# A change to a kernel

A Trainium2 kernel in raw Bass. Each change is traced through the code before it is run; then its result is given, and at the end why.

## The inputs

From the reference program:

~~~python
kernel_name = 'mk_adj_resnorm_d1_adj_512_05374a'
_drawn_inputs = setup_inputs
def setup_inputs(seed: int = 0):
    np.random.seed(seed)
    _w = jnp.asarray
    def _rec_inputs():
        import jax
        import jax.numpy as jnp
        _gk = jax.random.key(seed)
        x = -0.0002928 + 1 * jax.random.normal(jax.random.fold_in(_gk, 1), (8, 2048, 512), jnp.float32)
        _w = (1.0 + jnp.arange(2048, dtype=jnp.float32)) ** -0.5
        _w = _w / _w.mean()
        _pij = jnp.clip(0.0078125 * _w[:, None] * _w[None, :], 0.0, 1.0)
        _a = jax.random.uniform(jax.random.fold_in(_gk, 2), (8, 2048, 2048)) < _pij
        adj = _a.astype(jnp.int32)
        return x, adj
    x, adj = _rec_inputs()
    def _L0_gnn_setup():
        import jax, jax.numpy as jnp
        import numpy as np
        NEG_INF = -9000000000000000.0
        ALPHA = 0.2
        key = jax.random.key(seed)
        k1, k2, k3, k4, k5 = jax.random.split(key, 5)
        B, N, F_in, F_out, H = (4, 2048, 512, 64, 8)
        x = jax.random.normal(k1, (B, N, F_in), dtype=jnp.float32)
        adj = jax.random.randint(k2, (B, N, N), 0, 2, dtype=jnp.int32)
        W = jax.random.normal(k3, (H, F_in, F_out), dtype=jnp.float32) * (1.0 / np.sqrt(F_in))
        a1 = jax.random.normal(k4, (H, F_out), dtype=jnp.float32) * (1.0 / np.sqrt(2 * F_out))
        a2 = jax.random.normal(k5, (H, F_out), dtype=jnp.float32) * (1.0 / np.sqrt(2 * F_out))
        return {'x': x, 'adj': adj, 'W': W, 'a1': a1, 'a2': a2}
    _L0_gnn_all = _L0_gnn_setup()
    _L0_gnn_in = {k: v for k, v in _L0_gnn_all.items() if k in ('W', 'a1', 'a2', )}
    del _L0_gnn_all
    return {
        "x": x,
        "adj": adj,
        "L0_gnn_W": _L0_gnn_in["W"],
        "L0_gnn_a1": _L0_gnn_in["a1"],
        "L0_gnn_a2": _L0_gnn_in["a2"],
    }
def setup_inputs(seed=0):
    import zlib
    import numpy as np
    out = dict(_drawn_inputs(seed))
    spreads = {}
    factors = {}
    for name, (base, spread) in spreads.items():
        noise = np.random.default_rng([zlib.crc32(name.encode()), seed]).standard_normal(out[name].shape)
        drawn = base * np.exp(spread * noise) if base else spread * noise
        out[name] = jnp.asarray(drawn.astype(out[name].dtype))
    for name, factor in factors.items():
        out[name] = (out[name] * factor).astype(out[name].dtype)
    return out
~~~

## The kernel

This version passes the check below. Parts that the changes do not touch are left out, as marked.

~~~python
from contextlib import ExitStack
import concourse.bass as bass
from concourse import mybir
P = 128
ALU = mybir.AluOpType
ACT = mybir.ActivationFunctionType
AX = mybir.AxisListType
F32 = mybir.dt.float32
F16 = mybir.dt.float16
BF16 = mybir.dt.bfloat16
FP8 = mybir.dt.float8e4
FP8_WIDE = mybir.dt.float8e5
U32 = mybir.dt.uint32
I32 = mybir.dt.int32
RMAX = bass.bass_isa.ReduceOp.max
SLOPE = 0.2
EPS_LN = 1e-5
SPLIT_TOP = 2.0 ** 14
TINY = 2.0 ** -80
STEEP = 2.0 ** 100
STEP_UP = 2.0 ** 15
BLK = 512
QUADS = 2
DVE_SLOTS = {1: {0: (7,), 1: ()}, 2: {0: (7,), 1: (7,)}, 3: {0: (6, 7), 1: (7,)}}
CUTS_EARLY = {0: (0, 1)}
CUTS_LATE = {0: (2, 3, 4, 5, 6, 7)}
CUTS = ((0, 1), (2,), (3,), (4,), (5,), (6,), (7,), ())
def cuts_of(k, h):
    if k == 0:
        return CUTS_EARLY.get(h, ()), CUTS_LATE.get(h, ())
    return CUTS[h], ()
def gat_kernel(nc, x, adj, W, a1, a2, out):
    B, N, F = x.shape
    H, _, O = W.shape
    O1 = O + 1
    FC = F // P
    JC = N // P
    IT = BLK // P
    KB = N // BLK
    JQ = JC // QUADS
    JH = JC // 2
    assert F == H * O == 512 and KB % 2 == 0 and H == 2 * IT == 8 and JC == IT * KB and FC == 4
    PIECES = 2 * IT
    UNITS = KB * H
    NBLK = B * KB
    TILE_UNIT = [3 * i // 2 for i in range(JC)]
    LOAD_UNIT = [max(v - 1, 0) for v in TILE_UNIT]
    XSUM_UNIT, S_UNIT, STURN_UNIT, STAT_UNIT = 24, 25, 27, 28
    H_BANKS = (7, 6, 2)
    def dve_slots(unit):
        k, h = divmod((unit - 2) % UNITS, H)
        if unit in (0, 1) or k * H + h == STAT_UNIT:
            return DVE_SLOTS[1]
        if (k and h in (2, 3)) or k * H + h in (0, STAT_UNIT + 1):
            return DVE_SLOTS[2]
        return DVE_SLOTS[3]
    FIRST = 6
    LOW = 32
    PARTS = 3
    S1_ROWS = PARTS * KB * H
    x_tiles = x.rearrange("b (c p e) f -> (b c) e p f", p=P, e=2)
    adj_tiles = adj.rearrange("b (c p e) j -> (b c) e p j", p=P, e=2)
    x_blocks = x.rearrange("b (k c p e) f -> (b k) p c (e f)", k=KB, p=P, e=2)
    out_blocks = out.rearrange("b (k c p e) f -> (b k) p c (e f)", k=KB, p=P, e=2)
    s1_rows = nc.dram_tensor("s1_rows", [(NBLK + KB) * H, BLK], F32, kind="Internal").ap()
    with ExitStack() as ctx:
        def sb(name, shape, dt):
            return ctx.enter_context(nc.sbuf_tensor(name, shape, dt))
        start = {}
        def sem(name, free=None):
            s = ctx.enter_context(nc.semaphore(name))
            start[s] = 0 if free is None else free + 1
            return s
        def at(signal, count):
            return count + start[signal]
        ps = ctx.enter_context(nc.psum_tensor("ps", [P, 8, 512], F32))
        BANK_S1 = 4
        BANK_X = 6
        BANK_MEAN = 6
        BANK_SUM = 7
        BANK_PARTS = 7
        b_both = sb("b_both", [P, JC, H, 2, O1], F16)
        b_hi, b_lo = b_both[:, :, :, 0, :], b_both[:, :, :, 1, :]
        d_hi = sb("d_hi", [P, JC, H, O1], F16)
        d_lo = sb("d_lo", [P, JC, H, O1], F16)
        maskT = [sb(f"maskT{i}", [P, JC // 2, 2 * BLK], FP8) for i in range(2)]
        m_pos = [sb(f"m_pos{i}", [P, JC // 2, 2 * BLK], FP8) for i in range(2)]
# ... lines 88 to 108 left out
        r_row = sb("r_row", [P, JC, H], F32)
        e_b = sb("e_b", [P, JC, H], F32)
        e_d = sb("e_d", [P, JC, H], F32)
        k_b = sb("k_b", [P, JC, H], F32)
        k_d = sb("k_d", [P, JC, H], F32)
        xmax = sb("xmax", [P, JC], F32)
        stat = sb("stat", [P, H + 1], F32)
        stat_all = sb("stat_all", [P, H + 1], F32)
        w_norm = sb("w_norm", [P, 1], F32)
        bound = sb("bound", [P, 1], F32)
        bound_next = sb("bound_next", [P, 1], F32)
        bound_inv = sb("bound_inv", [P, 1], F32)
        kappa = sb("kappa", [P, 1], F32)
        kappa_mean = sb("kappa_mean", [P, 1], F32)
        prod = sb("prod", [P, 512], F32)
        prod_d = sb("prod_d", [P, 512], F32)
        x_sum = sb("x_sum", [P, F], F32)
        mean_f = sb("mean_f", [P, H, O1], F32)
        mean_part = sb("mean_part", [P, H, O1], F16)
        mean_next = sb("mean_next", [P, H, O1], F16)
        mean = sb("mean", [P, H, O1], F16)
        neg_part = sb("neg_part", [P, IT, O1], F32)
        total = [sb(f"total{i}", [P, IT, O1], F32) for i in range(2)]
        den_inv = [sb(f"den_inv{i}", [P, IT], F32) for i in range(2)]
        den_scaled = [sb(f"den_scaled{i}", [P, IT], F32) for i in range(2)]
        ln_stats = sb("ln_stats", [P, IT, 6], F32)
        ln_mv = sb("ln_mv", [P, IT, 2], F32)
        ln_var = sb("ln_var", [P, IT], F32)
        minus_half = sb("minus_half", [P, IT], F32)
        ln_rstd = sb("ln_rstd", [P, IT], F32)
        ident = sb("ident", [P, P], F32)
        ones = sb("ones", [P, P], F32)
        tiny_bf = sb("tiny_bf", [P, P], BF16)
        w_loaded = sem("w_loaded")
        a_loaded = sem("a_loaded")
        adj_loaded = [sem(f"adj_loaded{i}") for i in range(2)]
        x_loaded = [sem(f"x_loaded{i}") for i in range(2)]
        first_loaded = [sem(f"first_loaded{i}") for i in range(FIRST)]
        s1_stored = sem("s1_stored")
        s1_loaded = [sem(f"s1_loaded{i}") for i in range(2)]
        out_stored = sem("out_stored", free=16)
        consts_made = sem("consts_made")
# ... lines 151 to 174 left out
        exp_made = sem("exp_made")
# ... lines 176 to 189 left out
        r_row_made = sem("r_row_made")
# ... lines 191 to 198 left out
        neg_made = sem("neg_made", free=1)
        pos_read = sem("pos_read", free=0)
        neg_read = sem("neg_read", free=1)
        unit_done = sem("unit_done", free=1)
        pos_summed = sem("pos_summed", free=1)
        total_made = sem("total_made")
        den_inverted = sem("den_inverted")
        den_made = sem("den_made")
# ... lines 207 to 212 left out
        y_normed = sem("y_normed")
        waited = {e.engine: sem(f"waited_{n}") for n, e in (("sp", nc.sync), ("pe", nc.tensor), ("act", nc.scalar),
                                                            ("dve", nc.vector), ("pool", nc.gpsimd))}
        def words(ap):
            return ap.bitcast(U32)
        def pairs(ap):
            return ap.bitcast(BF16)
        S = 2 * O1
        def slot(bank, it):
            return ps[:, bank + it // 2, it % 2 * S:(it % 2 + 1) * S]
        def slots(bank):
            return ps[:, bank:bank + 2, 0:2 * S].rearrange("p k (t l c) -> p k t c l", t=2, l=2)
        def first_x(i):
            if i % FIRST < 2:
                return x_in[i % FIRST][:]
            return m_neg[0][:].rearrange("p c i -> p (c i)").bitcast(F32)[:, (i % FIRST - 2) * F:(i % FIRST - 1) * F]
        def chunk(tile, j, i0, n):
            return tile[:, j // 2, 2 * i0 + j % 2:2 * (i0 + n):2]
        block = ctx.enter_context(nc.Block())
        @block.sync
        def _(sp):
            def load_s1(u, slot):
                sp.wait_ge(step_dve, at(step_dve, u - 1))
                sp.dma_start(s1_bc[slot][:], s1_rows[bass.ds(u, 1), :].rearrange("a n -> (a n)").partition_broadcast(P)
                             ).then_inc(s1_loaded[slot], 16)
            def load_piece(q, slot, pair, odd):
                sp.wait_ge(adj_cut, at(adj_cut, q - 1))
                sp.dma_start(adj_in[slot][:],
                             adj_tiles[bass.ds(pair, 1), odd, :, slot * JH * P:(slot + 1) * JH * P].rearrange("a p j -> (a p) j")
                             ).then_inc(adj_loaded[slot], 16)
            def turn_piece(q, slot, buf, it):
                sp.wait_ge(adj_cut, at(adj_cut, q + 1))
                sp.sem_inc(waited[sp.engine], 1)
                sp.dma_start_transpose(pairs(maskT[buf][:, slot * JH // 2:(slot + 1) * JH // 2, 2 * it * P:2 * (it + 1) * P]),
                                       pairs(adj_cut8[slot][:])).then_inc(piece_turned[slot], 16)
            def load_x(xi, slot, pair):
                sp.wait_ge(x_turned, at(x_turned, xi - 1))
                sp.wait_ge(x_maxed, at(x_maxed, xi - 1))
                sp.dma_start(x_in[slot][:], x_tiles[bass.ds(pair, 1), slot].rearrange("a p f -> (a p) f")
                             ).then_inc(x_loaded[slot], 16)
            def store_s1(n):
                sp.wait_ge(sT_copied, n + 1)
                for k in range(KB):
                    sp.dma_start(s1_rows[bass.ds((n * KB + k) * H, H), :], sT[32 * k:32 * k + H, :]
                                 ).then_inc(s1_stored, 16)
            def store_block(g, par):
                sp.wait_ge(y_normed, g + 1)
                sp.dma_start(out_blocks[bass.ds((g + NBLK) % NBLK, 1)].rearrange("a p c f -> (a p) c f"),
                             y[par][:].rearrange("p (c e) f -> p c (e f)", e=2)).then_inc(out_stored, 16)
            sp.sem_inc(out_stored, start[out_stored])
            for slot in range(2):
                sp.sem_inc(piece_turned[slot], start[piece_turned[slot]])
            for i in range(JC):
                if i >= FIRST:
# ... lines 267 to 288 left out
            with nc.Fori(0, B, engines=[sp.engine], hint_back_edge=True) as b:
                for k in range(KB):
                    g = b * KB + k
                    for h in range(H):
                        unit = k * H + h
                        u = g * H + h
                        if unit == 2:
                            with sp.If(b > 0):
                                store_block(g - 1, 1)
                        if unit == UNITS - 2:
                            sp.wait_ge(s1_stored, 16 * KB * (b + 2))
                        load_s1(u + 2, h % 2)
                        for t in range(JC):
                            if LOAD_UNIT[t] == unit == 0:
                                load_x(JC * (b + 1) + t, t % 2, ((b + 1) * (JC // 2) + t // 2) % (NBLK * IT // 2))
                        for i in cuts_of(k, h)[0] + cuts_of(k, h)[1]:
                            sp.wait_ge(neg_made, at(neg_made, H * g))
                            sp.sem_inc(waited[sp.engine], 1)
                            turn_piece(PIECES * (g + 1) + i, i % 2, (k + 1) % 2, i // 2)
                            load_piece(PIECES * (g + 1) + i + 2, i % 2,
                                       ((g + 1) * (IT // 2) + (i + 2) // 4) % (NBLK * IT // 2), (i + 2) // 2 % 2)
                        for t in range(JC):
                            if LOAD_UNIT[t] == unit > 0:
                                load_x(JC * (b + 1) + t, t % 2, ((b + 1) * (JC // 2) + t // 2) % (NBLK * IT // 2))
                        if unit == STURN_UNIT + 1:
                            store_s1(b + 1)
                        if h == 5:
                            if k:
                                store_block(g - 1, (k - 1) % 2)
            store_block(NBLK - 1, 1)
            sp.wait_ge(out_stored, at(out_stored, 16 * NBLK))
            for slot in range(2):
                sp.wait_ge(adj_loaded[slot], 16 * ((NBLK + 1) * IT + 1))
                sp.wait_ge(piece_turned[slot], at(piece_turned[slot], 16 * (NBLK + 1) * IT))
                sp.wait_ge(x_loaded[slot], 16 * NBLK * IT // 2)
                sp.wait_ge(s1_loaded[slot], 16 * (B * UNITS // 2 + 1))
        @block.tensor
        def _(pe):
            def turn_x(xi, tile, loaded, nth, slot):
                pe.wait_ge(xT_copied, at(xT_copied, xi - 1))
                pe.wait_ge(loaded, 16 * (nth + 1))
                for fc in range(FC):
                    mm = pe.transpose(ps[:, BANK_X + slot, fc * P:(fc + 1) * P],
                                      tile[:, fc * P:(fc + 1) * P], ident[:])
                mm.then_inc(x_turned, 1)
            def turn_x_sum(n):
                if type(n) is int:
                    pe.wait_ge(x_added, at(x_added, JC))
                else:
                    pe.wait_ge(x_summed, 16 * JC * n)
                pe.wait_ge(xT_copied, at(xT_copied, JC * (n + 1)))
                for fc in range(FC):
                    mm = pe.matmul(ps[:, BANK_SUM, fc:fc + 1], x_sum[:, fc * P:(fc + 1) * P], ones[:, 0:1],
                                   start=True, stop=True)
                mm.then_inc(x_sum_turned, 1)
            def sum_scores(n):
                pe.wait_ge(xT_copied, at(xT_copied, JC * (n + 1)))
                for fc in range(FC):
                    for k in range(KB):
                        mm = pe.matmul(ps[32 * k:32 * (k + 1), BANK_X, :], wa[:, fc, :], xT[:, fc, k * BLK:(k + 1) * BLK],
                                       start=(fc == 0), stop=(fc == FC - 1))
                mm.then_inc(sT_summed, 1)
            def turn_s1(n):
                pe.wait_ge(s1_cut, 4 * (n + 1))
                for t in range(IT):
                    mm = pe.matmul(ps[0:S1_ROWS, BANK_PARTS, t * P:(t + 1) * P],
                                   s1_parts[:, t, :, :, :].rearrange("p a k h -> p (a k h)"), ident_bf[:], start=True, stop=True)
                mm.then_inc(s1_turned, 1)
            def spread_s1(unit):
                pe.matmul(ps[:, BANK_S1 + unit % 2, :], s1_pick[:, unit:unit + 1].to_broadcast([S1_ROWS, P]), s1_T[:],
                          start=True, stop=True).then_inc(s1_spread, 1)
            def turn_scores(n):
                pe.wait_ge(sT_copied, n + 1)
                pe.wait_ge(x_sum_spread, n + 1)
                for t in range(IT):
                    mm = pe.transpose(ps[:, BANK_X + 1, t * P:(t + 1) * P], sT[:, t * P:(t + 1) * P], ident[:])
                mm.then_inc(s_turned, 1)
            def mean_h(n):
                pe.wait_ge(x_sum_spread, n + 1)
                for fc in range(FC):
                    mm = pe.matmul(ps[:, BANK_MEAN, :], prod[:, fc * P:(fc + 1) * P], W_sb[:, fc, :],
                                   start=(fc == 0), stop=(fc == FC - 1))
                mm.then_inc(h_mean_summed, 1)
# ... lines 372 to 392 left out
            with nc.Fori(0, B, engines=[pe.engine], hint_back_edge=True) as b:
                for jc in range(JC):
# ... lines 395 to 398 left out
                    if jc == 2:
                        pe.wait_ge(neg_read, at(neg_read, b * UNITS - 1))
                    if jc >= 3:
                        pe.wait_ge(hi_d_made, b * JC + jc - 2)
# ... lines 403 to 406 left out
                for k in range(KB):
                    g = b * KB + k
                    for h in range(H):
# ... lines 410 to 412 left out
                        if unit == 0:
                            pe.wait_ge(mean_made, b + 1)
                            pe.wait_ge(lo_made, at(lo_made, 2 * JC * b + JC - 1))
                            pe.sem_inc(waited[pe.engine], 1)
                        pe.wait_ge(pos_read, at(pos_read, u))
                        pe.sem_inc(waited[pe.engine], 1)
                        for qd in range(QUADS):
                            pe.wait_ge(pos_made, at(pos_made, QUADS * u + qd + 1))
                            pe.sem_inc(waited[pe.engine], 1)
                            if unit == 0 and qd:
                                pe.wait_ge(lo_made, at(lo_made, 2 * JC * (b + 1) - 7))
                                pe.sem_inc(waited[pe.engine], 1)
                            for it in range(IT):
                                acc = slot(0, it)
                                for j in range(qd * JQ, (qd + 1) * JQ):
                                    if unit == 0 and it == 0 and j >= JC - 3:
                                        pe.wait_ge(lo_made, at(lo_made, 2 * JC * b + 2 * j + 1))
                                        pe.sem_inc(waited[pe.engine], 1)
                                    mask = chunk(m_pos[hp], j, it * P, P).bitcast(FP8_WIDE)
                                    mm = pe.matmul(acc, mask, b_both[:, j, h, :, :], start=(j == 0 and it % 2 == 0),
# ... lines 433 to 453 left out
                        pe.wait_ge(neg_made, at(neg_made, u + 1))
                        pe.sem_inc(waited[pe.engine], 1)
                        pe.wait_ge(neg_read, at(neg_read, u - 1))
                        pe.sem_inc(waited[pe.engine], 1)
                        for it in range(IT):
                            acc = ps[:, 2 + hp, it * O1:(it + 1) * O1]
# ... lines 460 to 465 left out
        def _(act):
            def cut_piece(q, slot, nth):
                act.wait_ge(adj_loaded[slot], 16 * (nth + 1))
                act.sem_inc(waited[act.engine], 1)
                act.wait_ge(piece_turned[slot], at(piece_turned[slot], 16 * nth))
                act.sem_inc(waited[act.engine], 1)
                nc.scalar.activation(adj_cut8[slot][:], adj_in[slot][:], ACT.Relu, scale=STEEP, saturate=False
                                     ).then_inc(adj_cut, 1)
            def copy_xT(xi, slot, col):
                act.wait_ge(x_turned, at(x_turned, xi + 1))
                bank = ps[:, BANK_X + slot, :].rearrange("p (c n) -> p c n", c=FC)
                nc.scalar.activation(xT[:, :, col:col + P], bank, ACT.Copy).then_inc(xT_copied, 1)
            def copy_s1(n):
                act.wait_ge(s1_turned, n + 1)
                nc.scalar.activation(s1_T[:], ps[0:S1_ROWS, BANK_PARTS, :], ACT.Copy).then_inc(s1_T_copied, 1)
            def copy_scores(n):
                act.wait_ge(sT_summed, n + 1)
                nc.scalar.activation(sT[:], ps[:, BANK_X, :], ACT.Copy).then_inc(sT_copied, 1)
            def exponentials(n):
                act.wait_ge(s_rel_made, n + 1)
                nc.scalar.activation(e_b[:], s2_rel[:], ACT.Exp)
                nc.scalar.activation(e_d[:], s2_rel[:], ACT.Exp, scale=SLOPE)
                nc.scalar.activation(r_next[:], r_in[:], ACT.Exp, scale=SLOPE - 1.0).then_inc(exp_made, 1)
            def compare(u, h, unit):
                act.wait_ge(s1_spread, u + 1)
                act.sem_inc(waited[act.engine], 1)
                act.wait_ge(neg_made, at(neg_made, u - 1))
                act.sem_inc(waited[act.engine], 1)
                act.wait_ge(pos_summed, at(pos_summed, u - 1))
                act.sem_inc(waited[act.engine], 1)
                for qd in range(QUADS):
                    for c in range(JQ):
# ... lines 498 to 518 left out
            with nc.Fori(0, B, engines=[act.engine], hint_back_edge=True) as b:
                for k in range(KB):
                    g = b * KB + k
                    for h in range(H):
# ... lines 523 to 530 left out
                        if unit == STURN_UNIT:
                            copy_scores(b + 1)
                        if unit == STAT_UNIT + 2:
                            copy_s1(b + 1)
                        if unit < UNITS - 1:
                            compare(u + 1, (h + 1) % H, unit + 1)
                        else:
                            exponentials(b + 1)
                            with act.If(b < B - 1):
                                act.wait_ge(s2_turned, b + 2)
                                act.sem_inc(waited[act.engine], 1)
                                compare(u + 1, 0, 0)
                        for i in late:
                            cut_piece(PIECES * (g + 1) + i, i % 2, (g + 1) * IT + i // 2)
        @block.vector
        def _(dve):
            V = nc.vector
            def max_x(tile, loaded, nth, col):
                dve.wait_ge(loaded, 16 * (nth + 1))
                V.tensor_reduce(xmax[:, col:col + 1], tile, AX.X, ALU.max,
                                apply_absolute_value=True).then_inc(x_maxed, 1)
            def take_pos(u, h):
                hp = h % 2
                dve.wait_ge(pos_summed, at(pos_summed, u + 1))
                dve.wait_ge(att_made, at(att_made, u - 1))
                dve.sem_inc(waited[dve.engine], 1)
                V.tensor_reduce(total[hp][:], slots(0), AX.X, ALU.add).then_inc(pos_read, 1)
            def take_neg(u, h, it0):
                hp = h % 2
                r = r_row[:, it0:it0 + IT, h:h + 1].to_broadcast([P, IT, O1])
                dve.wait_ge(unit_done, at(unit_done, u + 1))
                neg = ps[:, 2 + hp, 0:IT * O1].rearrange("p (t c) -> p t c", t=IT)
                V.tensor_tensor(neg_part[:], neg, r, ALU.mult).then_inc(neg_read, 1)
                dve.wait_ge(neg_read, at(neg_read, u + 1))
                V.tensor_tensor(total[hp][:], total[hp][:], neg_part[:], ALU.add).then_inc(total_made, 1)
                dve.wait_ge(total_made, u + 1)
                V.reciprocal(den_inv[hp][:], total[hp][:, :, O]).then_inc(den_inverted, 1)
            def ln_first_half(g, par):
                dve.wait_ge(y_made, 16 * (g + 1))
                for t in range(IT // 2):
                    V.bn_stats(ln_stats[:, t, :], y[par][:, t, :])
            def ln_statistics(g, par):
                for t in range(IT // 2, IT):
                    ins = V.bn_stats(ln_stats[:, t, :], y[par][:, t, :])
                ins.then_inc(ln_stats_made, 1)
                dve.wait_ge(ln_stats_made, g + 1)
                dve.sem_inc(waited[dve.engine], 1)
                for t in range(IT):
                    ins = V.bn_aggr(ln_mv[:, t, :], ln_stats[:, t, :])
                ins.then_inc(ln_mv_made, 1)
                dve.wait_ge(ln_mv_made, g + 1)
                V.tensor_scalar(ln_var[:], ln_mv[:, :, 1], EPS_LN, None, ALU.add).then_inc(ln_var_made, 1)
            def ln_apply(g, par):
                dve.wait_ge(ln_rstd_made, g + 1)
                for t in range(IT):
                    ins = V.tensor_scalar(y[par][:, t, :], y[par][:, t, :], ln_mv[:, t, 0:1], ln_rstd[:, t:t + 1],
                                          ALU.subtract, ALU.mult)
                ins.then_inc(y_normed, 1)
            def spread_x_sum(n):
                dve.wait_ge(x_sum_turned, n + 1)
                for fc in range(FC):
                    ins = V.tensor_scalar(prod[:, fc * P:(fc + 1) * P], ones[:], ps[:, BANK_SUM, fc:fc + 1], None,
                                          ALU.mult)
                ins.then_inc(x_sum_spread, 1)
            def score_maxima(n):
                dve.wait_ge(s_turned, n + 1)
                V.tensor_copy(s_col[:].rearrange("p (k t) s -> p t k s", t=IT),
                              ps[:, BANK_X + 1, :].rearrange("p (t k s) -> p t k s", t=IT, k=KB)[:, :, :, 0:2 * H]
                              ).then_inc(s_col_copied, 1)
                dve.wait_ge(s_col_copied, n + 1)
                dve.wait_ge(x_maxed, at(x_maxed, JC * (n + 1)))
                V.tensor_reduce(stat[:, 0:H], s_col[:, :, H:2 * H].rearrange("p j k -> p k j"), AX.X, ALU.max)
                V.tensor_reduce(stat[:, H:H + 1], xmax[:], AX.X, ALU.max).then_inc(stat_made, 1)
            def cut_s1(n):
                s1 = s_col[:].rearrange("p (k t) s -> p t k s", t=IT)[:, :, :, 0:H]
                V.tensor_copy(s1_parts[:, :, 0, :, :], s1).then_inc(s1_cut, 1)
                dve.wait_ge(s1_cut, 4 * n + 1)
                V.tensor_tensor(s1_rest[:], s1, s1_parts[:, :, 0, :, :], ALU.subtract).then_inc(s1_cut, 1)
                dve.wait_ge(s1_cut, 4 * n + 2)
                V.tensor_copy(s1_parts[:, :, 1, :, :], s1_rest[:]).then_inc(s1_cut, 1)
                dve.wait_ge(s1_cut, 4 * n + 3)
                V.tensor_tensor(s1_parts[:, :, 2, :, :], s1_rest[:], s1_parts[:, :, 1, :, :], ALU.subtract).then_inc(s1_cut, 1)
            def exponents(n):
                dve.wait_ge(stat_spread, n + 1)
                top = stat_all[:, 0:H].unsqueeze(1).to_broadcast([P, JC, H])
                V.tensor_tensor(s2_rel[:], s_col[:, :, H:2 * H], top, ALU.subtract)
                V.tensor_tensor(r_in[:], s_col[:, :, 0:H], top, ALU.add).then_inc(r_sum_made, 1)
                V.tensor_scalar(bound_next[:], stat_all[:, H:H + 1], w_norm[:, 0:1], 1e-20, ALU.mult, ALU.max
                                ).then_inc(bound_step, 1)
                dve.wait_ge(r_sum_made, n + 1)
                V.tensor_scalar(r_in[:], r_in[:], 0.0, None, ALU.max).then_inc(s_rel_made, 1)
                dve.wait_ge(bound_step, 3 * n + 1)
                V.reciprocal(bound_inv[:], bound_next[:]).then_inc(bound_step, 1)
                dve.wait_ge(bound_step, 3 * n + 2)
                V.tensor_scalar(kappa[:], bound_inv[:], SPLIT_TOP, None, ALU.mult)
                V.tensor_scalar(kappa_mean[:], bound_inv[:], SPLIT_TOP / N, None, ALU.mult
                                ).then_inc(bound_step, 1)
                dve.wait_ge(bound_step, 3 * n + 3)
            def no_edge(n):
                both = slice(0, 2 * LOW)
                dve.wait_ge(h_mean_summed, n + 1)
                V.tensor_scalar(mean_f[both, :, 0:O], ps[both, BANK_MEAN, :].rearrange("p (h o) -> p h o", h=H),
                                kappa_mean[both, 0:1], None, ALU.mult).then_inc(mean_step, 1)
                dve.wait_ge(mean_step, 2 * n + 1)
                V.tensor_copy(mean_part[both], mean_f[both]).then_inc(mean_step, 1)
                V.tensor_copy(mean_next[0:1], mean_f[0:1])
                dve.wait_ge(mean_step, 2 * n + 2)
                V.tensor_tensor(mean_next[LOW:LOW + 1], mean_f[LOW:LOW + 1], mean_part[LOW:LOW + 1], ALU.subtract
                                ).then_inc(mean_next_made, 1)
            def turn_s2(n):
                s2 = s_col[:, :, H:2 * H]
                V.tensor_scalar(s2_steep[:], s2, STEEP, None, ALU.mult)
                V.tensor_scalar(s2_neg[:], s2, -1.0, None, ALU.mult).then_inc(s2_turned, 1)
                dve.wait_ge(s2_turned, n + 1)
            def batch_start(b):
                dve.wait_ge(exp_made, b + 1)
                V.tensor_copy(r_row[:], r_next[:]).then_inc(r_row_made, 1)
                V.tensor_scalar(k_b[:], e_b[:], kappa[:, 0:1], None, ALU.mult)
                V.tensor_scalar(k_d[:], e_d[:], kappa[:, 0:1], None, ALU.mult).then_inc(k_made, 1)
                V.tensor_scalar(b_hi[:, :, :, O], e_b[:], SPLIT_TOP, None, ALU.mult)
                V.tensor_scalar(d_hi[:, :, :, O], e_d[:], SPLIT_TOP, None, ALU.mult).then_inc(den_hi_made, 1)
                dve.wait_ge(mean_next_made, b + 1)
                V.tensor_copy(mean[:], mean_next[:]).then_inc(mean_made, 1)
                dve.wait_ge(den_hi_made, b + 1)
                V.scalar_tensor_tensor(out=b_lo[:, :, :, O], in0=e_b[:], scalar=SPLIT_TOP, in1=b_hi[:, :, :, O],
                                       op0=ALU.mult, op1=ALU.subtract)
                V.scalar_tensor_tensor(out=d_lo[:, :, :, O], in0=e_d[:], scalar=SPLIT_TOP, in1=d_hi[:, :, :, O],
                                       op0=ALU.mult, op1=ALU.subtract)
                dve.wait_ge(r_row_made, b + 1)
                dve.wait_ge(k_made, b + 1)
            def split_chunk(b, jc):
                bank = ps[:, H_BANKS[jc % 3], :].rearrange("p (h o) -> p h o", h=H)
                full_b = prod[:].rearrange("p (h o) -> p h o", h=H)
                full_d = prod_d[:].rearrange("p (h o) -> p h o", h=H)
                kb = k_b[:, jc, :].unsqueeze(2).to_broadcast([P, H, O])
                kd = k_d[:, jc, :].unsqueeze(2).to_broadcast([P, H, O])
                dve.wait_ge(h_summed, b * JC + jc + 1)
                V.tensor_tensor(b_hi[:, jc, :, 0:O], bank, kb, ALU.mult)
                dve.wait_ge(lo_made, at(lo_made, 2 * JC * b + 2 * jc - 1))
                V.tensor_tensor(full_b, bank, kb, ALU.mult).then_inc(hi_b_made, 1)
                V.tensor_tensor(d_hi[:, jc, :, 0:O], bank, kd, ALU.mult)
                dve.wait_ge(lo_made, at(lo_made, 2 * JC * b + 2 * jc))
                V.tensor_tensor(full_d, bank, kd, ALU.mult).then_inc(hi_d_made, 1)
            def compare(u, h, nth, unit):
                hp = h % 2
                dve.wait_ge(neg_made, at(neg_made, u - 1))
                dve.sem_inc(waited[dve.engine], 1)
                dve.wait_ge(s1_loaded[hp], 16 * (nth + 1))
                dve.sem_inc(waited[dve.engine], 1)
                for qd, chunks in dve_slots(unit).items():
                    for c in chunks:
                        j = qd * JQ + c
                        ins = V.tensor_scalar(chunk(m_pos[hp], j, 0, BLK).bitcast(FP8_WIDE), s1_bc[hp][:], s2_neg[:, j, h:h + 1],
                                              STEP_UP, ALU.is_gt, ALU.mult, saturate=False)
                ins.then_inc(step_dve, 1)
            def make_pos(u, h, mask, qd, first_of_block=None):
                hp = h % 2
                if qd == 0:
                    if first_of_block is not None:
                        for slot in range(2):
                            dve.wait_ge(piece_turned[slot], at(piece_turned[slot], 16 * IT * (first_of_block + 1)))
                            dve.sem_inc(waited[dve.engine], 1)
                    dve.wait_ge(step_dve, at(step_dve, u + 1))
                dve.wait_ge(step_act, at(step_act, QUADS * u + qd + 1))
                js = slice(qd * JQ // 2, (qd + 1) * JQ // 2)
                V.tensor_tensor(words(m_pos[hp][:, js, :]), words(m_pos[hp][:, js, :]),
                                words(mask[:, js, :]), ALU.bitwise_and).then_inc(pos_made, 1)
            def make_neg(u, h, mask):
                hp = h % 2
                dve.wait_ge(unit_done, at(unit_done, u - 1))
                dve.wait_ge(pos_made, at(pos_made, QUADS * (u + 1)))
                V.tensor_tensor(words(m_neg[hp][:]), words(m_pos[hp][:]), words(mask[:]), ALU.bitwise_xor
                                ).then_inc(neg_made, 1)
            def make_masks(u, h, mask, first_of_block=None, before=None):
                for qd in range(QUADS):
                    make_pos(u, h, mask, qd, first_of_block)
                if before is not None:
                    take_pos(u - 1, before)
                make_neg(u, h, mask)
# ... lines 710 to 712 left out
            V.nop().then_inc(neg_made, start[neg_made])
            V.nop().then_inc(pos_read, start[pos_read])
            V.nop().then_inc(neg_read, start[neg_read])
            V.memset(tiny_bf[:], TINY).then_inc(tiny_bf_made, 1)
            dve.wait_ge(consts_made, 1)
# ... lines 718 to 721 left out
            dve.wait_ge(pick_step, 2)
            V.tensor_tensor(s1_pick[:], s1_pick[:], ident_bf[0:S1_ROWS, 2 * KB * H:3 * KB * H], ALU.add).then_inc(pick_step, 1)
            V.memset(wa[:], 0.0)
            V.memset(mean_f[:], SPLIT_TOP)
            V.memset(mean_next[:], 0.0).then_inc(setup_step, 1)
            for i in range(JC):
# ... lines 728 to 731 left out
                if 4 <= i < 8:
                    fc = i - 4
                    ins = V.scalar_tensor_tensor(out=y[0][:, fc, :], in0=W_sb[:, fc, :], scalar=-1.0, in1=W_sb[:, fc, :],
                                                 op0=ALU.mult, op1=ALU.max)
                    if fc == FC - 1:
                        ins.then_inc(w_abs_made, 1)
                if i >= 8:
                    n, fc = divmod(i - 8, FC)
                    done = 1 + 2 * (i - 8)
                    dve.wait_ge(setup_step, done)
                    V.tensor_tensor(prod[:], W_sb[:, fc, :], y[1][:, n, :], ALU.mult).then_inc(setup_step, 1)
                    dve.wait_ge(setup_step, done + 1)
                    V.tensor_reduce(wa[:, fc, n * H:(n + 1) * H], prod[:].rearrange("p (h o) -> p h o", h=H),
                                    AX.X, ALU.add).then_inc(setup_step, 1)
            dve.wait_ge(setup_step, 1 + 2 * 2 * FC)
            V.nop().then_inc(wa_made, 1)
# ... lines 748 to 756 left out
            with nc.Fori(0, B, engines=[dve.engine], hint_back_edge=True) as b:
                batch_start(b)
                for jc in range(JC):
# ... lines 760 to 764 left out
                    if jc == 6:
                        compare(b * UNITS + 1, 1, b * (UNITS // 2), 1)
                    if jc in (7, 8):
                        make_pos(b * UNITS + 1, 1, maskT[0], jc - 7)
                    if jc == 9:
                        make_neg(b * UNITS + 1, 1, maskT[0])
                    for when, work in ((11, ln_first_half), (12, ln_statistics), (14, ln_apply)):
                        if jc == when:
                            with dve.If(b > 0):
                                work(KB * b - 1, 1)
                for k in range(KB):
                    g = b * KB + k
                    for h in range(H):
                        unit = k * H + h
                        u = g * H + h
                        if unit == UNITS - 1:
                            with dve.If(b < B - 1):
                                make_masks(u + 1, 0, maskT[0], g + 1)
# ... lines 783 to 785 left out
                        elif unit > 0:
                            make_masks(u + 1, h + 1, maskT[k % 2], before=h)
                        else:
                            take_pos(u, h)
                        if unit in TILE_UNIT:
                            t = TILE_UNIT.index(unit)
                            max_x(x_in[t % 2][:], x_loaded[t % 2], b * (JC // 2) + t // 2, t)
                        if unit == XSUM_UNIT + 1:
                            spread_x_sum(b + 1)
                        if unit == STAT_UNIT:
                            score_maxima(b + 1)
                            cut_s1(b + 1)
                        if unit == STAT_UNIT + 1:
                            exponents(b + 1)
                        if unit == STAT_UNIT + 2:
                            no_edge(b + 1)
                            turn_s2(b + 1)
                            dve.sem_inc(waited[dve.engine], 1)
                        for when, work in ((1, ln_first_half), (2, ln_statistics), (3, ln_apply)):
                            if h == when and k:
                                work(g - 1, (k - 1) % 2)
                        if unit < UNITS - 2:
                            compare(u + 2, (h + 2) % H, g * (H // 2) + (h + 2) // 2, unit + 2)
                        elif unit == UNITS - 2:
                            with dve.If(b < B - 1):
                                compare(u + 2, 0, (g + 1) * (H // 2), 0)
                        take_neg(u, h, k * IT)
            ln_first_half(NBLK - 1, 1)
            ln_statistics(NBLK - 1, 1)
            ln_apply(NBLK - 1, 1)
        @block.gpsimd
        def _(pool):
            G = nc.gpsimd
            def add_first_x(i):
                pool.wait_ge(x_added, at(x_added, i))
                pool.wait_ge(first_loaded[i % FIRST], 16 * (i // FIRST + 1))
                G.tensor_tensor(x_sum[:], x_sum[:], first_x(i), ALU.add).then_inc(x_added, 1)
            def add_x(xi, t, odd, pair):
                if t > 0:
                    pool.wait_ge(x_summed, 16 * xi)
                    pool.sem_inc(waited[pool.engine], 1)
                G.dma_start(x_sum[:], x_tiles[bass.ds(pair, 1), odd].rearrange("a p f -> (a p) f"),
                            accum_op=ALU.add).then_inc(x_summed, 16)
            def clear_x_sum(n):
                pool.wait_ge(x_sum_turned, n + 1)
                pool.sem_inc(waited[pool.engine], 1)
                G.memset(x_sum[:], 0.0).then_inc(x_sum_cleared, 1)
                pool.wait_ge(x_sum_cleared, n + 1)
                pool.sem_inc(waited[pool.engine], 1)
            def spread_maxima(n):
                pool.wait_ge(stat_made, n + 1)
                pool.sem_inc(waited[pool.engine], 1)
                G.partition_all_reduce(stat_all[:], stat[:], P, RMAX).then_inc(stat_spread, 1)
            def deviation(g):
                pool.wait_ge(ln_var_made, g + 1)
                G.tensor_tensor(ln_rstd[:], ln_var[:], minus_half[:], ALU.pow).then_inc(ln_rstd_made, 1)
            def divide_unit(u, h, g, par):
                hp = h % 2
                pool.wait_ge(den_inverted, u + 1)
                G.tensor_tensor(den_scaled[hp][:], den_inv[hp][:], bound[:].to_broadcast([P, IT]), ALU.mult
                                ).then_inc(den_made, 1)
                if h == 0:
                    pool.wait_ge(out_stored, at(out_stored, 16 * (g - 1)))
                pool.wait_ge(den_made, u + 1)
                G.tensor_tensor(y[par][:, :, h * O:(h + 1) * O], total[hp][:, :, 0:O],
                                den_scaled[hp][:].unsqueeze(2).to_broadcast([P, IT, O]), ALU.mult).then_inc(att_made, 1)
            def residual(g, par):
                pool.wait_ge(att_made, at(att_made, UNITS // KB * (g + 1)))
                pool.sem_inc(waited[pool.engine], 1)
                G.dma_start(y[par][:].rearrange("p (c e) f -> p c (e f)", e=2),
                            x_blocks[bass.ds((g + NBLK) % NBLK, 1)].rearrange("a p c f -> (a p) c f"),
                            accum_op=ALU.add).then_inc(y_made, 16)
            G.memset(ones[:], 1.0)
            G.memset(minus_half[:], -0.5)
            G.memset(x_sum[:], 0.0)
            G.memset(ident[:], 0.0).then_inc(ident_step, 1)
            pool.wait_ge(ident_step, 1)
            G.affine_select(out=ident[:], in_=ident[:], compare_op=ALU.not_equal, fill=1.0, base=0,
                            pattern=[[-1, P]], channel_multiplier=1).then_inc(ident_made, 1)
            pool.wait_ge(ident_made, 1)
            G.nop().then_inc(consts_made, 1)
            G.nop().then_inc(x_added, start[x_added])
            G.nop().then_inc(att_made, start[att_made])
            G.nop().then_inc(lo_made, start[lo_made])
            for i in range(JC):
                add_first_x(i)
            clear_x_sum(0)
            spread_maxima(0)
            with nc.Fori(0, B, engines=[pool.engine], hint_back_edge=True) as b:
                pool.wait_ge(bound_step, 3 * b + 3)
                pool.wait_ge(att_made, at(att_made, UNITS * b))
                pool.sem_inc(waited[pool.engine], 1)
                G.tensor_copy(bound[:], bound_next[:]).then_inc(bound_taken, 1)
                with pool.If(b > 0):
                    residual(KB * b - 1, 1)
                for jc in range(JC):
                    full_b = prod[:].rearrange("p (h o) -> p h o", h=H)
                    full_d = prod_d[:].rearrange("p (h o) -> p h o", h=H)
                    pool.wait_ge(hi_b_made, b * JC + jc + 1)
                    G.tensor_tensor(b_lo[:, jc, :, 0:O], full_b, b_hi[:, jc, :, 0:O], ALU.subtract).then_inc(lo_made, 1)
                    pool.wait_ge(hi_d_made, b * JC + jc + 1)
                    G.tensor_tensor(d_lo[:, jc, :, 0:O], full_d, d_hi[:, jc, :, 0:O], ALU.subtract).then_inc(lo_made, 1)
                    if jc == 12:
                        with pool.If(b > 0):
                            deviation(KB * b - 1)
                pool.wait_ge(bound_taken, b + 1)
                for k in range(KB):
                    g = b * KB + k
                    for h in range(H):
                        unit = k * H + h
                        if unit in TILE_UNIT:
                            t = TILE_UNIT.index(unit)
                            add_x(JC * b + t, t, t % 2, ((b + 1) * (JC // 2) + t // 2) % (NBLK * IT // 2))
                        if unit == XSUM_UNIT + 1:
                            clear_x_sum(b + 1)
                        if h == 3 and k:
                            deviation(g - 1)
                        if h == 0 and k:
                            residual(g - 1, (k - 1) % 2)
                        if h:
                            divide_unit(g * H + h - 1, h - 1, g, k % 2)
                        if unit == STAT_UNIT:
                            spread_maxima(b + 1)
                        if h == H - 1:
                            divide_unit(g * H + h, h, g, k % 2)
            residual(NBLK - 1, 1)
            deviation(NBLK - 1)
_INS = ["x", "adj", "L0_gnn_W", "L0_gnn_a1", "L0_gnn_a2"]
def kernel(**inputs):
    import numpy as _np
    import concourse.bacc as _bacc
    from concourse import mybir as _mybir
    from concourse.bass_utils import run_bass_kernel_spmd as _run
    nc = _bacc.Bacc("TRN2", target_bir_lowering=False, num_devices=1, dynamic_dma_scratch_size=1024)
    arrays, args = {}, []
    for name in _INS:
        a = _np.ascontiguousarray(inputs[name])
        arrays[f"in_{name}"] = a
        args.append(nc.dram_tensor(f"in_{name}", a.shape, _mybir.dt.from_np(a.dtype), kind="ExternalInput").ap())
    shape = arrays["in_x"].shape
    args.append(nc.dram_tensor("out_0", shape, _mybir.dt.float32, kind="ExternalOutput").ap())
# ... lines 927 to 930 left out
~~~

## The check

Each version is built for the chip and then run in the instruction-level simulator with its race detector on. The run must end, and the outputs must be finite and agree with the reference within bounds. A version can fail by a data race, a semaphore race, a deadlock, NaN or inf, wrong values, a read of memory that it has not written, or a refusal by the build. The simulator fills memory that was never written with NaN and refuses most reads of bytes that still belong to an earlier tile. The race detector takes semaphore waits and drains, with what follows from them, as order. Queue order serves between TensorE's matmuls and transposes, except in the row-tile case below; on another engine it does not order a compute instruction's write after an earlier compute instruction's read, whatever the distance. It also counts as data races, when nothing orders them, two engines on one PSUM bank and 32-partition quadrant, reads included; two matmuls from different row tiles of one tiling mode into one bank and quadrant; and two Pool instructions in which different Q7 cores both read or both write the same 16 partitions, the cores being counted from each operand's start partition. A wait on an engine's compute instruction covers its earlier compute instructions. Most reads of SBUF or PSUM bytes last written under another tensor's name are refused, padding included.

## Change 1, to the kernel above

~~~diff
--- before.py
+++ after.py
@@ -21,7 +21,7 @@
 STEP_UP = 2.0 ** 15
 BLK = 512
 QUADS = 2
-DVE_SLOTS = {1: {0: (7,), 1: ()}, 2: {0: (7,), 1: (7,)}, 3: {0: (6, 7), 1: (7,)}}
+DVE_SLOTS = {1: {0: (7,), 1: (7,)}, 2: {0: (6, 7), 1: (7,)}, 3: {0: (6, 7), 1: (6, 7)}}
 CUTS_EARLY = {0: (0, 1)}
 CUTS_LATE = {0: (2, 3, 4, 5, 6, 7)}
 CUTS = ((0, 1), (2,), (3,), (4,), (5,), (6,), (7,), ())
@@ -51,7 +51,7 @@
         k, h = divmod((unit - 2) % UNITS, H)
         if unit in (0, 1) or k * H + h == STAT_UNIT:
             return DVE_SLOTS[1]
-        if (k and h in (2, 3)) or k * H + h in (0, STAT_UNIT + 1):
+        if (k and h in (3, 4)) or k * H + h in (0, STAT_UNIT + 1):
             return DVE_SLOTS[2]
         return DVE_SLOTS[3]
     FIRST = 6
@@ -127,9 +127,10 @@
         mean_part = sb("mean_part", [P, H, O1], F16)
         mean_next = sb("mean_next", [P, H, O1], F16)
         mean = sb("mean", [P, H, O1], F16)
-        neg_part = sb("neg_part", [P, IT, O1], F32)
+        neg_part = [sb(f"neg_part{i}", [P, IT, O1], F32) for i in range(2)]
         total = [sb(f"total{i}", [P, IT, O1], F32) for i in range(2)]
-        den_inv = [sb(f"den_inv{i}", [P, IT], F32) for i in range(2)]
+        den = [sb(f"den{i}", [P, IT], F32) for i in range(2)]
+        minus_one = sb("minus_one", [P, IT], F32)
         den_scaled = [sb(f"den_scaled{i}", [P, IT], F32) for i in range(2)]
         ln_stats = sb("ln_stats", [P, IT, 6], F32)
         ln_mv = sb("ln_mv", [P, IT, 2], F32)
@@ -312,7 +313,7 @@
                                 load_x(JC * (b + 1) + t, t % 2, ((b + 1) * (JC // 2) + t // 2) % (NBLK * IT // 2))
                         if unit == STURN_UNIT + 1:
                             store_s1(b + 1)
-                        if h == 5:
+                        if h == 6:
                             if k:
                                 store_block(g - 1, (k - 1) % 2)
             store_block(NBLK - 1, 1)
@@ -560,11 +561,7 @@
                 r = r_row[:, it0:it0 + IT, h:h + 1].to_broadcast([P, IT, O1])
                 dve.wait_ge(unit_done, at(unit_done, u + 1))
                 neg = ps[:, 2 + hp, 0:IT * O1].rearrange("p (t c) -> p t c", t=IT)
-                V.tensor_tensor(neg_part[:], neg, r, ALU.mult).then_inc(neg_read, 1)
-                dve.wait_ge(neg_read, at(neg_read, u + 1))
-                V.tensor_tensor(total[hp][:], total[hp][:], neg_part[:], ALU.add).then_inc(total_made, 1)
-                dve.wait_ge(total_made, u + 1)
-                V.reciprocal(den_inv[hp][:], total[hp][:, :, O]).then_inc(den_inverted, 1)
+                V.tensor_tensor(neg_part[hp][:], neg, r, ALU.mult).then_inc(neg_read, 1)
             def ln_first_half(g, par):
                 dve.wait_ge(y_made, 16 * (g + 1))
                 for t in range(IT // 2):
@@ -643,6 +640,8 @@
                 V.tensor_scalar(s2_neg[:], s2, -1.0, None, ALU.mult).then_inc(s2_turned, 1)
                 dve.wait_ge(s2_turned, n + 1)
             def batch_start(b):
+                dve.wait_ge(neg_read, at(neg_read, UNITS * b))
+                dve.sem_inc(waited[dve.engine], 1)
                 dve.wait_ge(exp_made, b + 1)
                 V.tensor_copy(r_row[:], r_next[:]).then_inc(r_row_made, 1)
                 V.tensor_scalar(k_b[:], e_b[:], kappa[:, 0:1], None, ALU.mult)
@@ -801,7 +800,7 @@
                             no_edge(b + 1)
                             turn_s2(b + 1)
                             dve.sem_inc(waited[dve.engine], 1)
-                        for when, work in ((1, ln_first_half), (2, ln_statistics), (3, ln_apply)):
+                        for when, work in ((2, ln_first_half), (3, ln_statistics), (4, ln_apply)):
                             if h == when and k:
                                 work(g - 1, (k - 1) % 2)
                         if unit < UNITS - 2:
@@ -841,8 +840,14 @@
                 G.tensor_tensor(ln_rstd[:], ln_var[:], minus_half[:], ALU.pow).then_inc(ln_rstd_made, 1)
             def divide_unit(u, h, g, par):
                 hp = h % 2
+                pool.wait_ge(pos_read, at(pos_read, u + 1))
+                pool.sem_inc(waited[pool.engine], 1)
+                pool.wait_ge(neg_read, at(neg_read, u + 1))
+                G.tensor_tensor(total[hp][:], total[hp][:], neg_part[hp][:], ALU.add).then_inc(total_made, 1)
+                pool.wait_ge(total_made, u + 1)
+                G.tensor_tensor(den[hp][:], total[hp][:, :, O], minus_one[:], ALU.pow).then_inc(den_inverted, 1)
                 pool.wait_ge(den_inverted, u + 1)
-                G.tensor_tensor(den_scaled[hp][:], den_inv[hp][:], bound[:].to_broadcast([P, IT]), ALU.mult
+                G.tensor_tensor(den_scaled[hp][:], den[hp][:], bound[:].to_broadcast([P, IT]), ALU.mult
                                 ).then_inc(den_made, 1)
                 if h == 0:
                     pool.wait_ge(out_stored, at(out_stored, 16 * (g - 1)))
@@ -857,6 +862,7 @@
                             accum_op=ALU.add).then_inc(y_made, 16)
             G.memset(ones[:], 1.0)
             G.memset(minus_half[:], -0.5)
+            G.memset(minus_one[:], -1.0)
             G.memset(x_sum[:], 0.0)
             G.memset(ident[:], 0.0).then_inc(ident_step, 1)
             pool.wait_ge(ident_step, 1)
@@ -898,7 +904,7 @@
                             add_x(JC * b + t, t, t % 2, ((b + 1) * (JC // 2) + t // 2) % (NBLK * IT // 2))
                         if unit == XSUM_UNIT + 1:
                             clear_x_sum(b + 1)
-                        if h == 3 and k:
+                        if h == 4 and k:
                             deviation(g - 1)
                         if h == 0 and k:
                             residual(g - 1, (k - 1) % 2)
~~~

### Trace

1. The diff, hunk by hunk.
- `DVE_SLOTS`: the chunks that DVE `compare` writes into `m_pos[hp]`; touches `step_dve`, and the left-out ScalarE share.
- `dve_slots`: `h in (2, 3)` becomes `(3, 4)`.
- Buffers: `neg_part` becomes two `[P, 4, 65]` F32 tiles; `den_inv` is renamed `den`; `minus_one` `[P, 4]` is new.
- SP: `store_block` moves from h 5 to h 6 (`y_normed`, `out_stored`).
- `take_neg`: keeps only the multiply into `neg_part[hp]`; the waits on `neg_read` and `total_made`, the add and the reciprocal go.
- `batch_start`: new wait on `neg_read` before the write of `r_row`.
- DVE layer-norm stages move from h 1, 2, 3 to h 2, 3, 4.
- `divide_unit` on Pool gains waits on `pos_read` and `neg_read`, the add into `total[hp]`, and a `pow` into `den[hp]`.
- `G.memset(minus_one[:], -1.0)`.
- Pool `deviation` moves from h 3 to h 4.

2. Constants: N = 2048, H = 8, O1 = 65, IT = 4, KB = 4, JC = 16, JQ = 8, UNITS = 32. `at` adds `free + 1`: `pos_read` starts at 1, `neg_read` and `unit_done` at 2. The start of `att_made` is left out; `take_pos` and `residual` use it through `at`.

3. DVE slots. Every set is non-empty, so `ins.then_inc(step_dve, 1)` still fires once per unit. Set 1 gives j = 7, 15; set 2 gives 6, 7, 15; set 3 gives 6, 7, 14, 15, all below JC. Do the extra DVE writes land unordered? They follow `dve.wait_ge(neg_made, at(neg_made, u - 1))`, and `make_pos` waits `step_dve` at u + 1 before qd 0, which covers all chunks of that `compare`. The body of the ScalarE `compare`, which decides which chunks ScalarE writes, is left out.

4. Does DVE overwrite `m_pos[hp]` for unit u + 2 while TensorE still reads it for unit u? `compare(u + 2)` waits for `make_neg(u)`, and runs after `make_masks(u + 1, before=h)`, whose `take_pos(u)` waited `pos_summed` at u + 1. At unit 0, `take_pos(u, h)` is called directly before it. That wait is per unit, not per chunk, so chunks 6, 14, 15 are covered like 7.

5. Pool add, read after write. For u = 0: `pos_read` ≥ 2 and `neg_read` ≥ 3. `take_pos(0)` raises `pos_read` from 1 to 2, `take_neg(0)` raises `neg_read` from 2 to 3. For u = 100: 102 and 103; for u = 255: 257 and 258. Each is the count reached by that unit's own instruction. After the start `nop`, each semaphore is raised only by DVE compute instructions, in order, so the wait has one meaning.

6. Does `take_neg(u)` overwrite `neg_part[hp]` before Pool has read it for u − 2? `take_pos(u)` waits `att_made` at u − 1, that is u − 1 increments, the final multiply of `divide_unit(u - 2)`. That instruction comes after the Pool add of u − 2, and a wait on an engine's compute instruction covers its earlier compute instructions. `take_pos(u)` precedes `take_neg(u)` in DVE order for unit 0 and for `before=h`; lines 783 to 785, which hold the h = 7 cases, are left out. For u = 0, 1 there is no earlier reader. The same wait guards DVE's rewrite of `total[hp]` against the Pool add, `pow` and multiply of u − 2.

7. Pool neighbours. The add increments `total_made`; `pool.wait_ge(total_made, u + 1)` precedes the `pow`; `den_inverted` precedes `den_scaled`; `den_made` precedes the write of `y`. Is `den[hp]` rewritten at u while the multiply of u − 2 reads it? Pool itself waited `den_made` ≥ u − 1 after that read. Is `total[hp]` rewritten by the add while the `y` multiply of u − 2 reads it? The add waits `pos_read` of u, which follows DVE's `att_made` wait, closing the chain. All operands start at partition 0 with 128 partitions, so no two Q7 cores share partitions. All are SBUF and F32; PSUM stays on DVE.

8. `minus_one`: written by the memset before `G.memset(ident[:], 0.0).then_inc(ident_step, 1)`, and `pool.wait_ge(ident_step, 1)` covers it. `den[hp]` is first written by the `pow`, then read. `pow` on Pool with one strided input `total[hp][:, :, O]`, shape `[P, 4]`, matches `minus_one`. The base is a sum of positive terms plus the `tiny_bf` contribution whose matmuls are left out; x^−1 of a positive x equals the old reciprocal up to rounding. On the accuracy of `pow` the Trainium skill does not say.

9. Removed waits in `take_neg`. The `neg_read` wait ordered the read of `r_row` before its rewrite. The new wait is `neg_read` ≥ 32b + 2: 2 for b = 0, met by the start `nop`; 34 for b = 1, met by `take_neg(31)`; 226 for b = 7. Did the removed waits order anything else on DVE? `total_made` covered DVE work issued before the add of unit 31: `exponents`, `no_edge`, `turn_s2`, `compare`. All are issued before `take_neg(31)`'s multiply, so the new wait covers them at batch start. Within a batch, `make_neg` waits `pos_made` and `make_pos` waits `step_dve` every unit, both DVE increments, so earlier DVE reads stay covered one unit later. `ln_stats` rewritten at h 2 after the `bn_aggr` of the previous block: `ln_mv_made` was waited. `ln_mv` rewrite after `ln_apply` reads: many such self-waits lie between.

10. Layer-norm schedule, deadlock question. DVE h 2 waits `y_made`; Pool issues `residual(g - 1)` at h 0 after `att_made` of block g − 1. DVE h 3 gives `ln_var_made`; Pool `deviation` at h 4 follows `divide_unit` of h 2, needing `take_neg` of h 2, already issued. DVE h 4 `ln_apply` waits `ln_rstd_made`; before it `take_pos` of h 4 needs the divide of h 2, which Pool issues at h 3. No cycle. SP at h 6 waits `y_normed` from DVE h 4, which needs only `s1` loads issued by SP at h ≤ 1 and earlier compares. `y[par]` is reused at block g + 1, h 0, behind `out_stored` at 16(g): for k > 0 the store was issued at h 6 of block g without any Pool dependence later than `deviation`. Store counts are unchanged.

11. Batch boundary. `take_pos` of unit 0 needs the divide of u − 2, issued in Pool's previous batch; Pool's last divide needs `take_neg(31)`, issued before `batch_start`. `bound` is rewritten behind `att_made` at 32b. Growth in SBUF is 1040 + 16 bytes per partition; the total cannot be formed.

12. Weighing. No printed line shows a fault. The riskiest new access is DVE's write of `neg_part[hp]` against Pool's read two units earlier, closed by `dve.wait_ge(att_made, at(att_made, u - 1))` in `take_pos`. Remaining risks rest on left-out lines: the ScalarE chunk share, the h = 7 path and SBUF space. The forecast is a pass.

Verdict before the run: it passes the check (chance of passing: 80 in 100).

### Result

The version passed the check. It also gave the right result on a Trainium2 chip.

## Why change 1 passed

A near version failed with a data race:

~~~text
RaceCondition: Single-core race (core 0)
WRITE(r_row) without proper synchronization with prior op READ(r_row) which is DVE instruction #499, but this WRITE is only synchronized with DVE instructions through #496.
Prior Instruction I-11515 : DVE TensorTensor wait:S[unit_done]>=R[DVE_tmp_11421] out=[dt.float32@neg_part1_set:[[260, 128], [1, 260]]] in=[dt.float32@ps_set+1536:[[4096, 128], [1, 260]], dt.float32@r_row_set+103:[[128, 128], [8, 4], [0, 65]]] op=AluOpType.mult  update:S[neg_read]++1
[cut]
~~~

From that version to this one:

~~~diff
--- before.py
+++ after.py
@@ -641,4 +641,6 @@
                 dve.wait_ge(s2_turned, n + 1)
             def batch_start(b):
+                dve.wait_ge(neg_read, at(neg_read, UNITS * b))
+                dve.sem_inc(waited[dve.engine], 1)
                 dve.wait_ge(exp_made, b + 1)
                 V.tensor_copy(r_row[:], r_next[:]).then_inc(r_row_made, 1)
~~~

The weakest place was `V.tensor_copy(r_row[:], r_next[:])` in `batch_start`, the only printed write of `r_row`. It comes shortly after the previous batch's last `take_neg` multiply on DVE. The deciding rule is the check's own: off TensorE, queue order does not order a compute instruction's write after an earlier compute instruction's read.

In the original kernel, `dve.wait_ge(neg_read, at(neg_read, u + 1))` inside `take_neg` gave that order. The change removed it, and `dve.wait_ge(neg_read, at(neg_read, UNITS * b))` restores it. The count is 32b + 2: 34 at b = 1, reached by unit 31's multiply, and 226 at b = 7.

The near version lacks this wait. Its prior instruction I-11515 is that multiply:
- It writes `neg_part1`, so hp = 1.
- It reads `ps_set+1536`, which is 3 × 512, bank `2 + hp`.
- It reads `r_row_set+103`, which is 12 × 8 + 7, so `it0` = 12 and h = 7, a batch's last unit.

The write, cut from the message and likely the copy above, was ordered only through #496, while the read is #499. `exp_made` does not cover it: `exponentials` waits on `s_rel_made`, raised earlier, at `STAT_UNIT + 1`.

The near version on a chip: not run. The Trainium skill's "VectorE: DVE Perf Modes" measures a same-engine read-after-write hazard, not this direction.

The trace in hindsight. Step 9 decided it: it tied the removed `neg_read` wait to `r_row` and counted 2, 34 and 226 correctly. Step 12 ranked `neg_part[hp]` riskiest, while the near version broke at `r_row`.

Step 10 is false at "s1 loads issued by SP at h ≤ 1". DVE reaches `ln_apply` at h 4 after `compare(u + 2)` of h 3, which needs `load_s1(u + 2)` issued at h 3. Its word "only" is false too: `max_x`, which DVE runs before `ln_apply`, waits `x_loaded`, and SP issues those loads at `LOAD_UNIT`, for unit 12 at unit 11. For both loads the bound is h ≤ 3, still before the store at h 6.

Steps 3 and 6 rested on left-out lines, and step 8 guessed the `tiny_bf` term. The pass settles the ScalarE chunk share, the h = 7 path, SBUF space and `pow` accuracy for these inputs.

To carry over. When work moves off an engine and takes that engine's waits on its own semaphores with it, list the earlier reads those waits covered. Then check each later rewrite of those buffers on the same engine, above all at the loop boundary.
